# A change to a kernel

A Trainium2 kernel in raw Bass. Each change is traced through the code before it is run; then its result is given, and at the end why.

## The inputs

From the reference program:

~~~python
kernel_name = 'mk_gnn_preln_d2_gnn_r32_e559c8'
~~~

The reference program's inputs, by name, type and shape:

~~~text
x: float32 [512, 1024]
src: int32 [8192]
dst: int32 [8192]
edge_weight: float32 [8192]
L0_gnn_W_hh: float32 [2048, 1024]
L0_gnn_b_hh: float32 [1024]
L0_gnn_W_oo: float32 [2048, 1024]
L0_gnn_b_oo: float32 [1024]
L0_gnn_W_ho: float32 [2048, 1024]
L0_gnn_b_ho: float32 [1024]
L0_gnn_W_a: float32 [1024, 1]
L0_gnn_b_a: float32 [1]
L0_gnn_W_hn: float32 [2048, 1024]
L0_gnn_b_hn: float32 [1024]
L0_gnn_W_on: float32 [2048, 1024]
L0_gnn_b_on: float32 [1024]
L1_gnn_W: float32 [1024, 1024]
L1_gnn_b: float32 [1024]
~~~

## The kernel

This version passes the check below. Parts that the changes do not touch are left out, as marked.

~~~python
from contextlib import ExitStack
import concourse.bass as bass
from concourse import mybir
from concourse.alu_op_type import AluOpType as ALU
ACT = mybir.ActivationFunctionType
AX = mybir.AxisListType
F32, F32R, BF16, F16 = mybir.dt.float32, mybir.dt.float32r, mybir.dt.bfloat16, mybir.dt.float16
F8, U8, I32 = mybir.dt.float8e4, mybir.dt.uint8, mybir.dt.int32
P = 128
EPS = 1e-5
TINY = 1e-30
BIG = float(2 ** 20)
MARK = 64.0
MARK_F8 = 2.0
TILE_HH, TILE_OO = 2, 12
BLOCK_H = 1
def tile_order(T):
    first = 16
    runs = [(0, first, T - first)]
    runs.append((T - first, TILE_OO, first - TILE_OO))
    runs.append((T - TILE_OO, TILE_HH, TILE_OO - TILE_HH))
    runs.append((T - TILE_HH, 0, TILE_HH))
    return runs
class Step:
    def __init__(self, eng, sem):
        self.eng, self.sem, self.n = eng, sem, 0
    def __call__(self, ins):
        self.n += 1
        ins.then_inc(self.sem, 1)
        self.eng.wait_ge(self.sem, self.n)
def build(nc, x, src, dst, edge_w, W_hh, b_hh, W_oo, b_oo, W_ho, b_ho, W_a, b_a, W_hn, b_hn, W_on, b_on,
          W_1, b_1, out):
    N, D = x.shape
    E = src.shape[0]
    B, K, T = N // P, D // P, E // P
    H = D // 2
    CT = 8
    NC = T // CT
    CE = CT * P
    RUNS = tile_order(T)
    TE = T - TILE_HH
    kind_of = lambda i: 0 if i < T - TILE_OO else 1
    kinds = [(W_ho, b_ho), (W_oo, b_oo)]
    UNITS = 2 * len(kinds)
    C_TOP = K * UNITS
    C_HH = C_TOP + 2 * K
    C_BOT = C_HH + 2 * K
    C_L1 = C_BOT + 2 * K
    C_END = C_L1 + K
# ... lines 50 to 62 left out
    with ExitStack() as ctx:
        place = [(nc.sbuf_base + 31) // 32 * 32]
        size = {F32: 4, F32R: 4, I32: 4, BF16: 2, F16: 2, U8: 1}
        def sb(name, shape, dt, over=None):
            n = size[dt]
            for d in shape[1:]:
                n *= d
            at = place[0] if over is None else over
            t = nc.alloc_sbuf_tensor_at(name, shape, dt, offset=at)
            if over is None:
                place[0] += (n + 31) // 32 * 32
                assert place[0] <= nc.sbuf_usable_end, (name, place[0])
            return t, at
        def sem(name):
            return ctx.enter_context(nc.semaphore(name))
        banks = ctx.enter_context(nc.psum_tensor("banks", [P, 8 * H], F32))
        bank = [banks[:, i * H:(i + 1) * H] for i in range(8)]
        xf, at = sb("xf", [P, B, D], F32)
        STAGE = 8
        stage, _ = sb("stage", [P, STAGE, H], F32, over=at)
        fT_hi, _ = sb("fT_hi", [P, K, N], F32R)
        fT_lo, _ = sb("fT_lo", [P, K, N], F32R)
        SLOTS = 4
# ... lines 86 to 89 left out
        RING = 4
# ... lines 91 to 99 left out
        ROWS, REPS = 5, 6
# ... lines 101 to 104 left out
        h_edge, at = sb("h_edge", [P, 2, TILE_HH, D], F32)
        adj, _ = sb("adj", [P, B, N], F32, over=at)
        wa_rep, _ = sb("wa_rep", [P, D], F32)
        bias, at = sb("bias", [P, 2, D], F32)
# ... lines 109 to 115 left out
        nibble, _ = sb("nibble", [1, T // 8, 4], F32, over=at_e + 3 * T // 2 * 4)
        ident, _ = sb("ident", [P, P], F32)
        node_no, _ = sb("node_no", [P, N], F16)
        zeros, _ = sb("zeros", [P, P], BF16)
# ... lines 120 to 146 left out
        deg_out, _ = sb("deg_out", [P, B], F32)
        wsum, _ = sb("wsum", [P, B], F32)
        w_out, _ = sb("w_out", [P, B], F32)
        f_dst, _ = sb("f_dst", [P, B], F32)
        f_src, _ = sb("f_src", [P, B], F32)
        rden, _ = sb("rden", [P, B], F32)
        mx, _ = sb("mx", [P, B], F32)
        mrest, _ = sb("mrest", [P, B], F32)
        mpart, _ = sb("mpart", [P, B, 3], BF16)
        table = [[nc.dram_tensor(f"table{k}{s}", [N, D], F32, kind="Internal").ap() for s in range(2)]
                 for k in range(3)]
        h_row = nc.dram_tensor("h_row", [N, D], F32, kind="Internal").ap()
        lift_row = nc.dram_tensor("lift_row", [NC, CT, P], F32, kind="Internal").ap()
        h_out = sem("h_out"); hh_in = [[sem(f"hh_in{side}{r}") for r in range(TILE_HH)] for side in range(2)]; hhT_ready = sem("hhT_ready"); hh_hi_done = sem("hh_hi_done"); hh_lo_done = sem("hh_lo_done"); hh_logits = sem("hh_logits"); h_back = sem("h_back")
        words_ready = sem("words_ready"); x_in = [sem(f"x_in{b}") for b in range(B)]
        ids_in = sem("ids_in"); wa_in = sem("wa_in")
        dst_in = [sem(f"dst_in{s}") for s in range(REPS)]
        bias_in = [sem(f"bias_in{s}") for s in range(2)]
        w_in = [sem(f"w_in{s}") for s in range(SLOTS)]
        stored = [sem(f"stored{s}") for s in range(STAGE)]
        row_in = [sem(f"row_in{s}") for s in range(ROWS)]
        hi_done = sem("hi_done"); lo_done = sem("lo_done"); chunk_used = sem("chunk_used")
        bank_done = sem("bank_done"); evac = sem("evac")
        consts = sem("consts"); own = sem("dve_step"); consts2 = sem("pool_consts_own")
        idsf_ready = sem("idsf_ready"); idsT_ready = sem("idsT_ready"); ids_ready = sem("ids_ready")
        var_ready = sem("var_ready"); rstd_ready = sem("rstd_ready")
        h_pre = sem("h_pre"); h_ready = sem("h_ready"); hT_ready = sem("hT_ready")
        fT_hi_done = sem("fT_hi_done"); fT_lo_done = sem("fT_lo_done")
        member_done = sem("member_done"); count_done = sem("count_done"); edge_done = sem("edge_done")
        lift_ready = sem("lift_ready"); lift_out = sem("lift_out"); lift_in = sem("lift_in"); max_done = sem("max_done")
        pair_ready = sem("pair_ready"); odd_ready = sem("odd_ready"); even_ready = sem("even_ready"); own_act = sem("act_step"); adj_done = sem("adj_done"); adj_full = sem("adj_full")
        adj_ready = sem("adj_ready"); adjT_done = sem("adjT_done"); adjwT_ready = sem("adjwT_ready")
        wsum_ready = sem("wsum_ready"); wdeg_ready = sem("wdeg_ready"); fac_ready = sem("fac_ready")
        mpart_ready = sem("mpart_ready"); me_done = sem("me_done"); arg_ready = sem("arg_ready"); ex_ready = sem("ex_ready")
        adjT_hi_done = sem("adjT_hi_done"); adjT_lo_done = sem("adjT_lo_done")
        hn_hi_done = sem("hn_hi_done"); hn_lo_done = sem("hn_lo_done")
        z_done = sem("z_done"); x_again = sem("x_again")
        x2_step = sem("x2_step"); t_ready = sem("t_ready"); out_ready = sem("out_ready")
        out_stored = sem("out_stored")
        TOP, HH, BOT, L1 = UNITS, UNITS + 1, UNITS + 2, UNITS + 3
        first_chunk = {TOP: C_TOP, HH: C_HH, BOT: C_BOT, L1: C_L1}
        done_before = {TOP: 7 * UNITS, HH: 7 * UNITS + 6, BOT: 7 * UNITS + 9, L1: 7 * UNITS + 15}
        def bank_ready(eng, unit, j):
            first, before = first_chunk.get(unit, K * unit), done_before.get(unit, 7 * unit)
            if unit == BOT:
                if j in (1, 7):
                    eng.wait_ge(chunk_used, first + (K if j == 1 else 2 * K))
                else:
                    eng.wait_ge(bank_done, before + max(j, 1))
            elif unit == TOP:
                if j in (1, 7):
                    eng.wait_ge(chunk_used, first + (2 * K if j == 1 else K))
                else:
                    eng.wait_ge(bank_done, before + (j - 1 if j > 1 else 6))
            elif j == (3 if unit == HH else 7):
                eng.wait_ge(chunk_used, first + (2 * K if unit == HH else K))
            else:
                eng.wait_ge(bank_done, before + j + 1)
        MIX = 48
        EDGES_BY = [0] * C_BOT
        for c in range(20, C_BOT):
# ... lines 208 to 211 left out
            elif c < C_HH:
                n = 30 + min(c - 35, 10)
            else:
                n = min(40 + (c - C_HH + 1) // 2, MIX)
            EDGES_BY[c] = n
        LIFT_AFTER = (24, 28, 33, 38, 46, C_HH + 15)
        SEND_AFTER = (26, 30, 34, 40, 47, C_HH + 15)
        FETCH_AFTER = (27, 31, 36, 42, C_HH, C_HH + 15)
        MAX_AFTER = (29, 34, 38, 45, C_HH + 8)
        def pairs_after(i):
            return range(2 * i, 2 * i + 2) if i < TE - MIX - 1 else range(2 * i, T // 2)
        SP_LIFT = 6
        def send_lift(eng, c):
            eng.wait_ge(lift_ready, c + 1)
            for a in range(0, P, 32):
                eng.dma_start(lift_row[c, :, a:a + 32], liftT[a:a + CT, c % 2, :]).then_inc(lift_out, 16)
        def fetch_lift(eng, c):
            eng.wait_ge(lift_out, 16 * 4 * (c + 1))
            eng.wait_ge(count_done, 2 * B)
            if c >= 1:
                eng.wait_ge(max_done, B * c)
            eng.dma_start(lift[:, :], lift_row[c].rearrange("t p -> (t p)").partition_broadcast(P)).then_inc(lift_in, 16)
        block = ctx.enter_context(nc.Block())
        AB = ((0, 0), (0, 1), (1, 0))
        fT, wS, hn, adjT = (fT_hi, fT_lo), (w_hi, w_lo), (hn_hi, hn_lo), (adjT_hi, adjT_lo)
        @block.sync
        def _(sp):
            for b in range(B):
                sp.dma_start(xf[:, b, :], x[b * P:(b + 1) * P, :]).then_inc(x_in[b], 16)
            for a, arr in enumerate((src, dst, edge_w)):
                tgt = ids_row[:, a, :] if a < 2 else ids_rowf[:, a, :]
                for i0, t0, n in RUNS:
                    sp.dma_start(tgt[i0:i0 + n], arr[t0 * P:(t0 + n) * P].rearrange("(t p) -> t p", p=P)).then_inc(ids_in, 16)
            def load(c):
                if c >= SLOTS:
                    sp.wait_ge(lo_done, c - SLOTS + 1)
                sp.dma_start(w_raw[:, c % SLOTS, :], chunk_rows(c)).then_inc(w_in[c % SLOTS], 16)
            def load_bias(n, vec):
                sp.dma_start(bias[:, n % 2, :], vec.partition_broadcast(P)).then_inc(bias_in[n % 2], 16)
            LEAD = 7
# ... lines 252 to 257 left out
            sp.wait_ge(h_ready, B)
            sp.dma_start(h_row.rearrange("(b p) d -> p b d", p=P), xf[:, :, :]).then_inc(h_out, 16)
            for c in range(SLOTS, K + LEAD):
                load(c)
# ... lines 262 to 297 left out
        def _(pool):
            pool.memset(ident[:, :], 0.0).then_inc(consts2, 1)
            pool.iota(node_no[:, :], [[1, N]], base=0, channel_multiplier=0,
                      allow_small_or_imprecise_dtypes=True).then_inc(consts, 1)
# ... lines 302 to 310 left out
            def power(n, dst_t, src_t, ready, done):
                pool.wait_ge(ready, n)
                pool.tensor_tensor(dst_t[:, :], src_t[:, :], nhalf[:, :], ALU.pow).then_inc(done, 1)
            power(1, rstd, veps, var_ready, rstd_ready)
            pool.wait_ge(ids_ready, 1)
            def fetch(i):
                kind, slot = kind_of(i), i % ROWS
                if i >= ROWS:
                    pool.wait_ge(edge_done, i - ROWS + 1)
                for side in range(2):
                    pool.indirect_dma_start(out=rows[:, slot, side, :], out_offset=None, in_=table[kind][side],
                                            in_offset=bass.IndirectOffsetOnAxis(ap=ids_i[:, side, i:i + 1], axis=0)
                                            ).then_inc(row_in[slot], 16)
            def tables_stored(kind):
                for s in range(STAGE):
                    pool.wait_ge(stored[s], 16 * 2 * (kind + 1))
# ... lines 327 to 340 left out
            for pair in range(T // 2):
                pool.wait_ge(adj_done, T // 2 + pair - (RING - 1))
                t = 2 * pair
                pool.tensor_scalar(pick_src[pair % RING][:, 0, :], node_no[:, :], ids_f[:, 0, t:t + 1], None,
                                   ALU.is_equal).then_inc(even_ready, 1)
            for n in range(B):
                power(2 + n, rstd, veps, var_ready, rstd_ready)
        @block.scalar
        def _(act):
            def dst_rep_load(c):
                i0 = c * CT
                for p0, t0, n in RUNS:
                    a, z = max(i0, p0), min(i0 + CT, p0 + n)
                    if a < z:
                        t = t0 + a - p0
                        act.dma_start(dst_rep[:, c % REPS, (a - i0) * P:(z - i0) * P],
                                      dst[t * P:(t + z - a) * P].partition_broadcast(P)).then_inc(dst_in[c % REPS], 16)
            def hi(c):
                act.wait_ge(w_in[c % SLOTS], 16 * (c // SLOTS + 1))
                if c >= 4:
                    act.wait_ge(chunk_used, c - 3)
                act.activation(w_hi[:, c % 4, :], w_raw[:, c % SLOTS, :], ACT.Copy).then_inc(hi_done, 1)
            hi(0)
            for b in range(B):
                act.wait_ge(h_pre, b + 1)
                act.activation(xf[:, b, :], xf[:, b, :], ACT.Relu).then_inc(h_ready, 1)
            hi(1)
            for f in range(K):
                act.wait_ge(hT_ready, f + 1)
                act.activation(fT_hi[:, f, :], bank[f][:, :], ACT.Copy).then_inc(fT_hi_done, 1)
            hi(2)
            for c in range(REPS):
                dst_rep_load(c)
            hi(3)
            def evacuate(u):
                if u == 0:
                    act.wait_ge(h_out, 16)
                for j in range(8):
                    e = 8 * u + j
                    bank_ready(act, u, j)
                    if e >= STAGE:
                        act.wait_ge(stored[e % STAGE], 16 * (e // STAGE))
                    act.activation(stage[:, e % STAGE, :], bank[j][:, :], ACT.Copy).then_inc(evac, 1)
            def count_nodes(half, b):
                act.wait_ge(member_done, (half + 1) * NC // 2)
                if half or b:
                    act.wait_ge(count_done, half * B + b)
                act.activation(tally[:, :], member[:, b, half * (E // 2):(half + 1) * (E // 2)], ACT.Copy,
                               accum_out=count[:, b, half:half + 1]).then_inc(count_done, 1)
            def high_of_edges(side):
                for g in range(K // 2):
                    act.wait_ge(hhT_ready, side * (K // 2) + g + 1)
                    act.activation(fT_hi[:, 2 * g:2 * g + 2, side * 2 * P:(side + 1) * 2 * P],
                                   bank[4 + g].rearrange("p (f e) -> p f e", f=2), ACT.Copy).then_inc(hh_hi_done, 1)
            sends = {after: c for c, after in enumerate(SEND_AFTER)}
            fetches = {after: c for c, after in enumerate(FETCH_AFTER)}
# ... lines 397 to 418 left out
            def pick(pair, tiles, first_pair):
                slot = pair % RING
                if first_pair + pair >= RING:
                    act.wait_ge(adj_done, first_pair + pair - (RING - 1))
                for r in tiles:
                    t = pair * 2 + r
                    act.activation(pick_src[slot][:, r, :].bitcast(F16), node_no[:, :], ACT.Abs, bias=ids_f[:, 0, t:t + 1],
                                   scale=-1.0).then_inc(own_act, 1)
                    mine[0] += 1
                act.wait_ge(own_act, mine[0])
                part = pick_src[slot][:, tiles[0]:2, :]
                act.activation(part, part.bitcast(F16), ACT.Relu, bias=ones_f[:, 0:1], scale=-1.0).then_inc(odd_ready, 1)
            for pair in range(T // 2):
                if pair == 0:
                    act.wait_ge(hh_logits, TILE_HH)
                pick(pair, (0, 1), 0)
            EARLY = 3
            for pair in range(EARLY):
                pick(pair, (1,), T // 2)
            act.wait_ge(arg_ready, 1)
            act.activation(ex[:, :], me[:, :], ACT.Exp, scale=-1.0).then_inc(ex_ready, 1)
            for s in range(B):
                act.wait_ge(adjT_done, s + 1)
                act.activation(adjwT[:, s, :], bank[4 + s][:, :], ACT.Copy).then_inc(adjwT_ready, 1)
            for pair in range(EARLY, T // 2):
                pick(pair, (1,), T // 2)
                if pair % CT == CT - 1:
                    act.wait_ge(h_back, 16)
                    b = pair // CT
                    act.activation(hn_hi[:, b, :], hf[:, b, :], ACT.Copy).then_inc(hn_hi_done, 1)
            for s in range(B):
                act.wait_ge(adjT_done, B + s + 1)
                act.activation(adjT_hi[:, s, :], bank[4 + s][:, :], ACT.Copy).then_inc(adjT_hi_done, 1)
            for c in range(C_BOT, C_BOT + 4):
                hi(c)
            for f in range(K):
                act.wait_ge(z_done, f + 1)
                act.activation(fT_hi[:, f, :], bank[f][:, :], ACT.Copy).then_inc(fT_hi_done, 1)
            act.wait_ge(adjwT_ready, B)
            for s in range(B):
                act.activation(adjT_hi[:, s, :], adjwT[:, s, :], ACT.Copy).then_inc(adjT_hi_done, 1)
            for c in range(C_BOT + 4, C_L1):
                hi(c)
            for b in range(B):
                act.wait_ge(h_pre, B + b + 1)
                act.activation(hn_hi[:, b, :], hf[:, b, :], ACT.Relu).then_inc(hn_hi_done, 1)
            for c in range(C_L1, C_L1 + 4):
                hi(c)
            for f in range(K):
                act.wait_ge(z_done, K + f + 1)
                act.activation(fT_hi[:, f, :], bank[f][:, :], ACT.Copy).then_inc(fT_hi_done, 1)
            for c in range(C_L1 + 4, C_END):
                hi(c)
        @block.vector
        def _(dve):
            step = Step(dve, own)
            def build_member(c, b):
                if b == 0:
                    dve.wait_ge(dst_in[c % REPS], 16 * dst_loads(c))
                ins = dve.tensor_scalar(member[:, b, c * CE:(c + 1) * CE], dst_rep[:, c % REPS, :],
                                        node_id[:, b:b + 1], MARK, ALU.is_equal, ALU.mult)
                if b == B - 1:
                    ins.then_inc(member_done, 1)
            def dst_loads(c):
                total = 0
                for cc in range(c % REPS, c + 1, REPS):
                    for p0, t0, n in RUNS:
                        total += max(cc * CT, p0) < min(cc * CT + CT, p0 + n)
                return total
            def norm_stats(blocks, arrived=None):
                for b in blocks:
                    if arrived is not None:
                        dve.wait_ge(arrived[b], 16)
                    for n in range(2):
                        ins = dve.bn_stats(stats[:, b, n, :], xf[:, b, n * H:(n + 1) * H])
                    step(ins)
                    ins = dve.bn_aggr(mv[:, b, :], stats[:, b, :, :])
                    step(ins)
            def lo(c):
                dve.wait_ge(hi_done, c + 1)
                if c >= 4:
                    dve.wait_ge(chunk_used, c - 3)
                dve.tensor_tensor(w_lo[:, c % 4, :], w_raw[:, c % SLOTS, :], w_hi[:, c % 4, :].bitcast(F32), ALU.subtract
                                  ).then_inc(lo_done, 1)
            norm_stats(range(B), x_in)
            dve.tensor_scalar(veps[:, :], mv[:, :, 1], EPS, None, ALU.add).then_inc(var_ready, 1)
            lo(0)
            dve.wait_ge(rstd_ready, 1)
            for b in range(B):
                dve.tensor_scalar(xf[:, b, :], xf[:, b, :], mv[:, b, 0:1], rstd[:, b:b + 1], ALU.subtract,
                                  ALU.mult).then_inc(h_pre, 1)
            dve.wait_ge(ids_in, 16 * 3 * len(RUNS))
            step(dve.tensor_copy(ids_rowf[:, 0:2, :], ids_row[:, 0:2, :]))
            dve.wait_ge(consts, 6)
            block_no = ids_row[:, 0, :].bitcast(F32)
            step(dve.tensor_scalar(block_no, ids_rowf[:, 1, :], float(P), None, ALU.is_ge))
            for b in range(2, B):
                step(dve.scalar_tensor_tensor(block_no, ids_rowf[:, 1, :], float(b * P), block_no, ALU.is_ge, ALU.add))
            dve.tensor_reduce(tile_lo[:, 0:1], block_no, AX.X, ALU.min)
            dve.tensor_reduce(tile_lo[:, 1:2], block_no, AX.X, ALU.max).then_inc(idsf_ready, 1)
            dve.wait_ge(idsT_ready, 1)
            step(dve.tensor_copy(ids_f[:, :, :], bank[K - 1][:, 0:3 * T].rearrange("p (a t) -> p a t", a=3)))
            dve.tensor_copy(ids_i[:, :, :], ids_f[:, 0:2, :]).then_inc(ids_ready, 1)
            for k, op in enumerate((ALU.min, ALU.max)):
                step(dve.tensor_reduce(pair_row[:, k, :], bank[K - 1][0:1, (3 + k) * T:(4 + k) * T].rearrange(
                    "o (p r) -> o p r", r=2), AX.X, op))
            for k in range(4):
                ins = dve.memset(nibble[:, :, k:k + 1], float(16 ** k))
            step(ins)
            step(dve.scalar_tensor_tensor(pair_row[:, 2, :], pair_row[:, 1, :], 4.0, pair_row[:, 0, :], ALU.mult, ALU.add))
            step(dve.tensor_tensor(nibble[:, :, :], nibble[:, :, :], pair_row[:, 2, :].rearrange("o (w k) -> o w k", k=4),
                                   ALU.mult))
            step(dve.tensor_reduce(pair_row[:, 0, 0:T // 8], nibble[:, :, :], AX.X, ALU.add))
            dve.tensor_copy(pair_word[:, :], pair_row[:, 0, 0:T // 8]).then_inc(words_ready, 1)
            def split3(parts, whole, n):
                src_ap = whole
                for k in range(3):
                    step(dve.tensor_copy(part16[:, :], src_ap))
                    step(dve.tensor_copy(parts[:, k, :], part16[:, :]))
                    if k < 2:
                        step(dve.tensor_tensor(rest[:, :], src_ap, parts[:, k, :], ALU.subtract))
                        src_ap = rest[:, :]
# ... lines 541 to 544 left out
            def edge(i):
                r = i % ROWS
                dve.wait_ge(row_in[r], (i // ROWS + 1) * 32)
                step(dve.tensor_tensor(rows[:, r, 0, :], rows[:, r, 0, :], rows[:, r, 1, :], ALU.add))
                dve.scalar_tensor_tensor(rows[:, r, 0, :], rows[:, r, 0, :], 0.0, wa_rep[:, :], ALU.max, ALU.mult,
                                         accum_out=logit[:, i:i + 1]).then_inc(edge_done, 1)
            def lift_chunk(c):
                a, z = c * CT, (c + 1) * CT
                dve.wait_ge(edge_done, min(z, TE))
                if c == NC - 1:
                    dve.wait_ge(hh_logits, TILE_HH)
                step(dve.tensor_scalar(lb[:, a:z], logit[:, a:z], ba_rep[:, 0:1], None, ALU.add))
                step(dve.tensor_scalar(lifted[:, c % 2, 0:CT], lb[:, a:z], BIG, None, ALU.add))
                if c >= 2:
                    dve.wait_ge(lift_out, 16 * 4 * (c - 1))
                dve.transpose(liftT[:, c % 2, :], lifted[:, c % 2, :]).then_inc(lift_ready, 1)
            def chunk_max(c):
                dve.wait_ge(lift_in, 16 * (c + 1))
                for b in range(B):
                    if c or b:
                        dve.wait_ge(max_done, B * c + b)
                    dve.tensor_tensor_reduce(masked[:, :], lift[:, :], member[:, b, c * CE:(c + 1) * CE], 1.0 / MARK, 0.0,
                                             ALU.mult, ALU.max, cmax[:, b, c:c + 1]).then_inc(max_done, 1)
            def evacuate(u):
                kind = u // 2
                dve.wait_ge(bias_in[kind % 2], 16 * (kind // 2 + 1))
                for j in range(8):
                    e = 8 * u + j
                    bank_ready(dve, u, j)
                    dve.wait_ge(stored[e % STAGE], 16 * (e // STAGE))
                    n = j % 2
                    dve.tensor_tensor(stage[:, e % STAGE, :], bank[j][:, :], bias[:, kind % 2, n * H:(n + 1) * H],
                                      ALU.add).then_inc(evac, 1)
            for c in range(1, 4):
                lo(c)
# ... lines 580 to 585 left out
            def keep_top(banks):
                for j in banks:
                    m, n = j // 2, j % 2
                    bank_ready(dve, TOP, j)
                    dve.tensor_tensor(xf[:, m, n * H:(n + 1) * H], bank[j][:, :],
                                      bias[:, 0 if m < BLOCK_H else 1, n * H:(n + 1) * H], ALU.add).then_inc(evac, 1)
            def low_of_edges(side):
                for g in range(K // 2):
                    dve.wait_ge(hh_hi_done, side * (K // 2) + g + 1)
                    part = (slice(None), slice(2 * g, 2 * g + 2), slice(side * 2 * P, (side + 1) * 2 * P))
                    dve.tensor_tensor(fT_lo[part], bank[4 + g].rearrange("p (f e) -> p f e", f=2),
                                      fT_hi[part].bitcast(F32), ALU.subtract).then_inc(hh_lo_done, 1)
# ... lines 598 to 600 left out
            for c in range(4, C_BOT):
# ... lines 602 to 605 left out
                for i in range(done, EDGES_BY[c]):
                    edge(i)
                done = max(done, EDGES_BY[c])
                if c == 19:
                    evacuate(1)
                if c == 35:
                    evacuate(3)
                    dve.wait_ge(count_done, 2 * B)
                    step(dve.tensor_reduce(deg_in[:, :], count[:, :, :], AX.X, ALU.add))
                if c == C_TOP + 11:
                    dve.wait_ge(bias_in[1], 32)
# ... lines 617 to 630 left out
            for r in range(TILE_HH):
                for n in range(2):
                    bank_ready(dve, HH, 2 * r + n)
                    ins = dve.tensor_tensor(h_edge[:, 0, r, n * H:(n + 1) * H], bank[2 * r + n][:, :],
                                            bias[:, 0, n * H:(n + 1) * H], ALU.add)
                step(ins)
                dve.scalar_tensor_tensor(h_edge[:, 0, r, :], h_edge[:, 0, r, :], 0.0, wa_rep[:, :], ALU.max, ALU.mult,
                                         accum_out=logit[:, TE + r:TE + r + 1]).then_inc(hh_logits, 1)
            def spread(word, pair, parts, first_pair):
# ... lines 640 to 643 left out
                with dve.Fori(lo_b, hi_b + 1) as b:
                    for r in range(2):
                        t = pair * 2 + r
                        dve.scalar_tensor_tensor(pick_dst[slot][:, r, :, bass.ds(b * P, P)],
                                                 node_no[:, None, bass.ds(b * P, P)].broadcast_to([P, 3, P]),
                                                 ids_f[:, 1, t:t + 1], parts[:, :, t:t + 1].broadcast_to([P, 3, P]),
                                                 ALU.is_equal, ALU.mult)
                dve.memset(pair_end[:, first_pair + pair:first_pair + pair + 1], 0.0).then_inc(pair_ready, 1)
            words = [dve.value_load(pair_word[0:1, q:q + 1], min_val=0, max_val=16 ** 4 - 1) for q in range(T // 8)]
# ... lines 653 to 662 left out
            dve.wait_ge(max_done, B * NC)
            step(dve.tensor_reduce(mx[:, :], cmax[:, :, :], AX.X, ALU.max))
            left = mx
            for k in range(3):
                ins = dve.tensor_copy(mpart[:, :, k], left[:, :])
                if k == 2:
                    ins.then_inc(mpart_ready, 1)
                else:
                    step(ins)
                    step(dve.tensor_tensor(mrest[:, :], left[:, :], mpart[:, :, k], ALU.subtract))
                    left = mrest
            dve.wait_ge(adj_full, 1)
            for b in range(B):
                ins = dve.tensor_reduce(wsum[:, b:b + 1], bank[b][:, :], AX.X, ALU.add)
            step(ins)
            step(dve.tensor_scalar(wsum[:, :], wsum[:, :], TINY, None, ALU.max))
            step(dve.tensor_scalar(deg_in[:, :], deg_in[:, :], 1.0 / MARK, 1.0, ALU.mult, ALU.max))
            step(dve.tensor_tensor(mrest[:, :], wsum[:, :], deg_in[:, :], ALU.mult))
            dve.tensor_copy(wsum[:, :], mrest[:, :]).then_inc(wsum_ready, 1)
            sums = bank[4][:, 0:4 * B].rearrange("p (b k) -> p b k", k=4)
            step(dve.tensor_scalar(deg_out[:, :], sums[:, :, 0], 1.0, None, ALU.max))
            step(dve.tensor_reduce(mrest[:, :], sums[:, :, 1:4], AX.X, ALU.add))
            step(dve.tensor_scalar(mrest[:, :], mrest[:, :], TINY, None, ALU.max))
            dve.tensor_tensor(w_out[:, :], mrest[:, :], deg_out[:, :], ALU.mult).then_inc(wdeg_ready, 1)
            dve.wait_ge(fac_ready, 1)
            for b in range(B):
                dve.tensor_scalar(adj[:, b, :], bank[b][:, :], f_dst[:, b:b + 1], None, ALU.mult).then_inc(adj_ready, 1)
            dve.wait_ge(me_done, 1)
            step(dve.tensor_reduce(me[:, :], bank[5][:, 0:3 * T].rearrange("p (t k) -> p t k", k=3), AX.X, ALU.add))
            step(dve.tensor_scalar(rest[:, :], me[:, :], 1.0 / MARK_F8, -BIG, ALU.mult, ALU.add))
            dve.tensor_tensor(me[:, :], rest[:, :], lb[:, :], ALU.subtract).then_inc(arg_ready, 1)
            dve.wait_ge(ex_ready, 1)
            split3(e_part, ex[:, :], T)
            for b in range(B):
                for q in range(2 * b, 2 * b + 2):
                    for k in range(4):
                        spread(words[q], q * 4 + k, e_part, T // 2)
                dve.wait_ge(hn_hi_done, b + 1)
                dve.tensor_tensor(hn_lo[:, b, :], hf[:, b, :], hn_hi[:, b, :].bitcast(F32), ALU.subtract
                                  ).then_inc(hn_lo_done, 1)
            dve.wait_ge(adj_full, 2)
            for b in range(B):
                ins = dve.tensor_reduce(wsum[:, b:b + 1], bank[b][:, :], AX.X, ALU.add)
            step(ins)
            step(dve.tensor_scalar(wsum[:, :], wsum[:, :], TINY, None, ALU.max))
            step(dve.reciprocal(rden[:, :], wsum[:, :]))
            for b in range(B):
                dve.tensor_scalar(adj[:, b, :], bank[b][:, :], rden[:, b:b + 1], None, ALU.mult).then_inc(adj_ready, 1)
            def low_of(dst_t, s, psum, hi_t, hi_sem, hi_n, done):
                dve.wait_ge(hi_sem, hi_n)
                dve.tensor_tensor(dst_t[:, s, :], psum, hi_t[:, s, :].bitcast(F32), ALU.subtract).then_inc(done, 1)
            for s in range(B):
                low_of(adjT_lo, s, bank[4 + s][:, :], adjT_hi, adjT_hi_done, s + 1, adjT_lo_done)
            for c in range(C_BOT, C_BOT + 4):
                lo(c)
            for f in range(K):
                low_of(fT_lo, f, bank[f][:, :], fT_hi, fT_hi_done, K + f + 1, fT_lo_done)
            for s in range(B):
                low_of(adjT_lo, s, adjwT[:, s, :], adjT_hi, adjT_hi_done, B + s + 1, adjT_lo_done)
            for c in range(C_BOT + 4, C_L1 - 4):
                lo(c)
            dve.wait_ge(x_again, 16 * B)
            dve.wait_ge(fac_ready, 2)
            def second_x(m):
                for n in range(2):
                    j, a, z = 2 * m + n, n * H, (n + 1) * H
                    bank_ready(dve, BOT, j)
                    step(dve.tensor_tensor(xf[:, m, a:z], bank[j][:, :], xf[:, m, a:z], ALU.add))
                    dve.scalar_tensor_tensor(xf[:, m, a:z], xf[:, m, a:z], 0.0, hf[:, m, a:z], ALU.max,
                                             ALU.add).then_inc(x2_step, 1)
                dve.wait_ge(x2_step, 2 * m + 2)
                norm_stats((m,))
            def root(m):
                dve.tensor_scalar(veps[:, :], mv[:, :, 1], EPS, None, ALU.add).then_inc(var_ready, 1)
            def second_h(m):
                dve.wait_ge(rstd_ready, 2 + m)
                step(dve.tensor_tensor(rstd[:, m:m + 1], rstd[:, m:m + 1], f_src[:, m:m + 1], ALU.mult))
                dve.tensor_scalar(hf[:, m, :], xf[:, m, :], mv[:, m, 0:1], rstd[:, m:m + 1], ALU.subtract,
                                  ALU.mult).then_inc(h_pre, 1)
            def second_h_lo(m):
                dve.wait_ge(hn_hi_done, B + m + 1)
                dve.scalar_tensor_tensor(hn_lo[:, m, :], hf[:, m, :], 0.0, hn_hi[:, m, :].bitcast(F32), ALU.max,
                                         ALU.subtract).then_inc(hn_lo_done, 1)
            second_x(0)
            root(0)
            for c in range(C_L1 - 4, C_L1):
                lo(c)
            second_h(0)
            for m in range(1, B):
                second_x(m)
                root(m)
                second_h_lo(m - 1)
                second_h(m)
            second_h_lo(B - 1)
            for c in range(C_L1, C_L1 + 4):
# ... lines 758 to 763 left out
            for j in range(8):
                m, n = j // 2, j % 2
                a, z = n * H, (n + 1) * H
                bank_ready(dve, L1, j)
                step(dve.tensor_tensor(out_stage[:, j, :], bank[j][:, :], bias[:, 1, a:z], ALU.add))
                dve.scalar_tensor_tensor(out_stage[:, j, :], out_stage[:, j, :], 0.0, xf[:, m, a:z], ALU.max,
                                         ALU.add).then_inc(out_ready, 1)
        @block.tensor
        def _(pe):
            pe.wait_ge(consts, 6)
            pe.wait_ge(idsf_ready, 1)
            for a in range(3):
                ins = pe.transpose(bank[K - 1][:, a * T:(a + 1) * T], ids_rowf[:, a, :], ident[0:T, 0:T])
            for k in range(2):
                ins = pe.transpose(bank[K - 1][0:1, (3 + k) * T:(4 + k) * T], tile_lo[:, k:k + 1], ident[0:T, 0:T])
            ins.then_inc(idsT_ready, 1)
            for b in range(B):
                pe.wait_ge(h_ready, b + 1)
                for f in range(K - 1):
                    ins = pe.transpose(bank[f][:, b * P:(b + 1) * P], xf[:, b, f * P:(f + 1) * P], ident[:, :])
                    if b == B - 1:
                        ins.then_inc(hT_ready, 1)
            pe.wait_ge(words_ready, 1)
            pe.wait_ge(ids_ready, 1)
            for b in range(B):
                ins = pe.transpose(bank[K - 1][:, b * P:(b + 1) * P], xf[:, b, (K - 1) * P:K * P], ident[:, :])
            ins.then_inc(hT_ready, 1)
            def chunk(c, k, slot, banks, evac_wait, first=False):
                pe.wait_ge(lo_done, c + 1)
                for j in banks:
                    if first and k == 0:
                        pe.wait_ge(fT_lo_done, j + 1)
                    if k == 0 and evac_wait is not None:
                        pe.wait_ge(evac, evac_wait + (j + 1))
                    m, n = j // 2, j % 2
                    for p, (a, b) in enumerate(AB):
                        ins = pe.matmul(bank[j][:, :], fT[a][:, k, m * P:(m + 1) * P],
                                        wS[b][:, slot, n * H:(n + 1) * H],
                                        start=(k == 0 and p == 0), stop=(k == K - 1 and p == 2))
                    if k == K - 1 and j != banks[-1]:
                        ins.then_inc(bank_done, 1)
                ins.then_inc(chunk_used, 1)
            ALL = range(8)
            for k in range(K):
                chunk(k, k, k % 4, ALL, None, first=True)
            with pe.Fori(1, UNITS) as u:
                for k in range(K):
# ... lines 811 to 815 left out
            def transpose_edges(side):
                for r in range(TILE_HH):
                    pe.wait_ge(hh_in[side][r], 16)
                for g in range(K // 2):
                    if side == 0:
                        pe.wait_ge(evac, 8 * UNITS + g + 3)
                    else:
                        pe.wait_ge(hh_lo_done, g + 1)
                    for i in range(2):
                        for r in range(TILE_HH):
                            f = 2 * g + i
                            ins = pe.transpose(bank[4 + g][:, (2 * i + r) * P:(2 * i + r + 1) * P],
                                               h_edge[:, side, r, f * P:(f + 1) * P], ident[:, :])
                    ins.then_inc(hhT_ready, 1)
            transpose_edges(0)
            pe.wait_ge(evac, 8 * UNITS + 8)
            for k in range(2 * K):
# ... lines 833 to 837 left out
                for j in range(2 * TILE_HH):
                    r, n = j // 2, j % 2
                    for p, (a, b) in enumerate(AB):
                        ins = pe.matmul(bank[j][:, :], fT[a][:, k % K, (2 * side + r) * P:(2 * side + r + 1) * P],
                                        wS[b][:, k % 4, n * H:(n + 1) * H],
                                        start=(k == 0 and p == 0), stop=(k == 2 * K - 1 and p == 2))
                    if k == 2 * K - 1 and j < 2 * TILE_HH - 1:
                        ins.then_inc(bank_done, 1)
                ins.then_inc(chunk_used, 1)
            def adj_clear():
                for b in range(B):
                    pe.matmul(bank[b][:, :], zeros[:, :], node_no[:, :], start=True, stop=True)
                pe.matmul(bank[4][:, 0:4 * B], zeros[:, :], node_no[:, 0:4 * B], start=True, stop=True)
            def adj_close(deg):
                if deg:
                    pe.matmul(bank[4][:, 0:4 * B], zeros[:, :], node_no[:, 0:4 * B], start=False, stop=True,
                              skip_group_check=True)
                for b in range(B):
                    ins = pe.matmul(bank[b][:, :], zeros[:, :], node_no[:, :], start=False, stop=True,
                                    skip_group_check=True)
                ins.then_inc(adj_full, 1)
            def adj_sum(first_pair, deg):
                for pair in range(T // 2):
                    k, slot = pair % 4, pair % RING
                    word = words[pair // 4]
                    lo, hi = pe.snap((word >> (4 * k)) & 3), pe.snap((word >> (4 * k + 2)) & 3)
                    pe.wait_ge(pair_ready, first_pair + pair + 1)
                    pe.wait_ge(odd_ready, first_pair + pair + 1)
                    if not deg:
                        pe.wait_ge(even_ready, pair + 1)
                    if deg:
                        for r in range(2):
                            for b in range(B):
                                pe.matmul(bank[4][:, 4 * b:4 * b + 4], pick_src[slot][:, r, b * P:(b + 1) * P],
                                          w_col[:, 2 * pair + r, :], start=False, stop=True, skip_group_check=True)
                    with pe.Fori(lo, hi + 1) as b:
                        for r in range(2):
                            for p in range(3):
                                pe.matmul(banks[:, bass.ds(b * H, H)], pick_dst[slot][:, r, p, bass.ds(b * P, P)],
                                          pick_src[slot][:, r, :], start=False, stop=True, skip_group_check=True)
                    pe.matmul(bank[4][:, 0:B], zeros[:, :], node_no[:, 0:B], start=False, stop=True,
                              skip_group_check=True).then_inc(adj_done, 1)
            def transpose_adj(n):
                for b in range(B):
                    pe.wait_ge(adj_ready, n + b + 1)
                for s in range(B):
                    for b in range(B):
                        ins = pe.transpose(bank[4 + s][:, b * P:(b + 1) * P], adj[:, b, s * P:(s + 1) * P], ident[:, :])
                    ins.then_inc(adjT_done, 1)
            words = [pe.value_load(pair_word[0:1, q:q + 1], min_val=0, max_val=16 ** 4 - 1) for q in range(T // 8)]
            pe.wait_ge(hh_logits, TILE_HH)
            pe.wait_ge(hh_lo_done, K)
            adj_clear()
            adj_sum(0, True)
            adj_close(True)
            pe.wait_ge(mpart_ready, 1)
            for t in range(T):
                for b in range(B):
                    ins = pe.matmul(bank[5][:, 3 * t:3 * t + 3], member[:, b, t * P:(t + 1) * P].bitcast(F8), mpart[:, b, :],
                                    start=(b == 0), stop=(b == B - 1))
            ins.then_inc(me_done, 1)
            pe.wait_ge(arg_ready, 1)
            pe.wait_ge(wdeg_ready, 1)
            transpose_adj(0)
            pe.wait_ge(adjwT_ready, B)
            adj_clear()
            adj_sum(T // 2, False)
            adj_close(False)
            transpose_adj(B)
            def features(order, n_adj, n_hn, first_layer):
                for i, s in enumerate(order):
                    pe.wait_ge(adjT_lo_done, n_adj + (s + 1 if i == 0 or n_adj == 0 else B))
                    pe.wait_ge(hn_lo_done, n_hn + i + 1)
                    for f in range(K):
                        if i == 0 and first_layer and f >= 4:
                            pe.wait_ge(adjT_lo_done, f - 3)
                        if i == 0 and not first_layer:
                            pe.wait_ge(x2_step, f + 1)
                        for p, (a, b) in enumerate(AB):
                            ins = pe.matmul(bank[f][:, :], hn[a][:, s, f * P:(f + 1) * P], adjT[b][:, s, :],
                                            start=(i == 0 and p == 0), stop=(i == B - 1 and p == 2))
                        if i == B - 1:
                            ins.then_inc(z_done, 1)
            def products(c0, blocks):
                banks = range(2 * blocks[0], 2 * blocks[-1] + 2)
                for k in range(K // 2):
                    chunk(c0 + k, k, k % 4, banks, None)
                for m in blocks:
                    for k in range(K // 2, K):
                        if m == blocks[0]:
                            pe.wait_ge(lo_done, c0 + k + 1)
                        for n in range(2):
                            for p, (a, b) in enumerate(AB):
                                ins = pe.matmul(bank[2 * m + n][:, :], fT[a][:, k, m * P:(m + 1) * P],
                                                wS[b][:, k % 4, n * H:(n + 1) * H],
                                                start=False, stop=(k == K - 1 and p == 2))
                            if k == K - 1 and 2 * m + n != banks[-1]:
                                ins.then_inc(bank_done, 1)
                        if m == blocks[-1]:
                            ins.then_inc(chunk_used, 1)
            features(range(B), 0, 0, True)
            pe.wait_ge(fT_lo_done, 2 * K)
            for k in range(K):
                chunk(C_BOT + k, k, k % 4, range(2), None)
            products(C_BOT + K, range(BLOCK_H, B))
            pe.wait_ge(adjT_lo_done, 2 * B)
# ... lines 944 to 946 left out
_INS = ["x", "src", "dst", "edge_weight", "L0_gnn_W_hh", "L0_gnn_b_hh", "L0_gnn_W_oo", "L0_gnn_b_oo", "L0_gnn_W_ho",
        "L0_gnn_b_ho", "L0_gnn_W_a", "L0_gnn_b_a", "L0_gnn_W_hn", "L0_gnn_b_hn", "L0_gnn_W_on", "L0_gnn_b_on",
        "L1_gnn_W", "L1_gnn_b"]
def kernel(**inputs):
# ... lines 951 to 956 left out
    for name in _INS:
        a = _np.ascontiguousarray(inputs[name])
        arrays[f"in_{name}_dram"] = a
        args.append(nc.dram_tensor(f"in_{name}_dram", a.shape, _mybir.dt.from_np(a.dtype), kind="ExternalInput").ap())
    out = nc.dram_tensor("out_0_dram", inputs["x"].shape, _mybir.dt.float32, kind="ExternalOutput").ap()
# ... lines 962 to 965 left out
~~~

## The check

Each version is built for the chip and then run in the instruction-level simulator with its race detector on. The run must end, and the outputs must be finite and agree with the reference within bounds. A version can fail by a data race, a semaphore race, a deadlock, NaN or inf, wrong values, a read of memory that it has not written, or a refusal by the build. The simulator fills memory that was never written with NaN and refuses most reads of bytes that still belong to an earlier tile.

## Change 1, to the kernel above

~~~diff
--- before.py
+++ after.py
@@ -175,7 +175,7 @@
         member_done = sem("member_done"); count_done = sem("count_done"); edge_done = sem("edge_done")
         lift_ready = sem("lift_ready"); lift_out = sem("lift_out"); lift_in = sem("lift_in"); max_done = sem("max_done")
         pair_ready = sem("pair_ready"); odd_ready = sem("odd_ready"); even_ready = sem("even_ready"); own_act = sem("act_step"); adj_done = sem("adj_done"); adj_full = sem("adj_full")
-        adj_ready = sem("adj_ready"); adjT_done = sem("adjT_done"); adjwT_ready = sem("adjwT_ready")
+        adj_ready = sem("adj_ready"); even_out = sem("even_out"); odd_out = sem("odd_out"); den_read = sem("den_read"); rden_ready = sem("rden_ready"); adjT_done = sem("adjT_done"); adjwT_ready = sem("adjwT_ready")
         wsum_ready = sem("wsum_ready"); wdeg_ready = sem("wdeg_ready"); fac_ready = sem("fac_ready")
         mpart_ready = sem("mpart_ready"); me_done = sem("me_done"); arg_ready = sem("arg_ready"); ex_ready = sem("ex_ready")
         adjT_hi_done = sem("adjT_hi_done"); adjT_lo_done = sem("adjT_lo_done")
@@ -446,6 +446,9 @@
                     act.wait_ge(h_back, 16)
                     b = pair // CT
                     act.activation(hn_hi[:, b, :], hf[:, b, :], ACT.Copy).then_inc(hn_hi_done, 1)
+            act.wait_ge(adj_full, 2)
+            for b in (1, 3):
+                act.activation(adj[:, b, :], bank[b][:, :], ACT.Copy).then_inc(odd_out, 1)
             for s in range(B):
                 act.wait_ge(adjT_done, B + s + 1)
                 act.activation(adjT_hi[:, s, :], bank[4 + s][:, :], ACT.Copy).then_inc(adjT_hi_done, 1)
@@ -701,13 +704,14 @@
                 dve.tensor_tensor(hn_lo[:, b, :], hf[:, b, :], hn_hi[:, b, :].bitcast(F32), ALU.subtract
                                   ).then_inc(hn_lo_done, 1)
             dve.wait_ge(adj_full, 2)
+            for b in (0, 2):
+                dve.tensor_copy(adj[:, b, :], bank[b][:, :]).then_inc(even_out, 1)
             for b in range(B):
                 ins = dve.tensor_reduce(wsum[:, b:b + 1], bank[b][:, :], AX.X, ALU.add)
-            step(ins)
+                ins.then_inc(den_read, 1)
+            dve.wait_ge(den_read, B)
             step(dve.tensor_scalar(wsum[:, :], wsum[:, :], TINY, None, ALU.max))
-            step(dve.reciprocal(rden[:, :], wsum[:, :]))
-            for b in range(B):
-                dve.tensor_scalar(adj[:, b, :], bank[b][:, :], rden[:, b:b + 1], None, ALU.mult).then_inc(adj_ready, 1)
+            dve.reciprocal(rden[:, :], wsum[:, :]).then_inc(rden_ready, 1)
             def low_of(dst_t, s, psum, hi_t, hi_sem, hi_n, done):
                 dve.wait_ge(hi_sem, hi_n)
                 dve.tensor_tensor(dst_t[:, s, :], psum, hi_t[:, s, :].bitcast(F32), ALU.subtract).then_inc(done, 1)
@@ -723,11 +727,13 @@
                 lo(c)
             dve.wait_ge(x_again, 16 * B)
             dve.wait_ge(fac_ready, 2)
+            dve.wait_ge(rden_ready, 1)
             def second_x(m):
                 for n in range(2):
                     j, a, z = 2 * m + n, n * H, (n + 1) * H
                     bank_ready(dve, BOT, j)
-                    step(dve.tensor_tensor(xf[:, m, a:z], bank[j][:, :], xf[:, m, a:z], ALU.add))
+                    step(dve.scalar_tensor_tensor(xf[:, m, a:z], bank[j][:, :], rden[:, m:m + 1], xf[:, m, a:z], ALU.mult,
+                                                  ALU.add))
                     dve.scalar_tensor_tensor(xf[:, m, a:z], xf[:, m, a:z], 0.0, hf[:, m, a:z], ALU.max,
                                              ALU.add).then_inc(x2_step, 1)
                 dve.wait_ge(x2_step, 2 * m + 2)
@@ -877,9 +883,9 @@
                                           pick_src[slot][:, r, :], start=False, stop=True, skip_group_check=True)
                     pe.matmul(bank[4][:, 0:B], zeros[:, :], node_no[:, 0:B], start=False, stop=True,
                               skip_group_check=True).then_inc(adj_done, 1)
-            def transpose_adj(n):
+            def transpose_adj():
                 for b in range(B):
-                    pe.wait_ge(adj_ready, n + b + 1)
+                    pe.wait_ge(adj_ready, b + 1)
                 for s in range(B):
                     for b in range(B):
                         ins = pe.transpose(bank[4 + s][:, b * P:(b + 1) * P], adj[:, b, s * P:(s + 1) * P], ident[:, :])
@@ -898,17 +904,24 @@
             ins.then_inc(me_done, 1)
             pe.wait_ge(arg_ready, 1)
             pe.wait_ge(wdeg_ready, 1)
-            transpose_adj(0)
+            transpose_adj()
             pe.wait_ge(adjwT_ready, B)
             adj_clear()
             adj_sum(T // 2, False)
             adj_close(False)
-            transpose_adj(B)
+            for b in range(B):
+                pe.wait_ge(odd_out if b % 2 else even_out, b // 2 + 1)
+                for s in range(B):
+                    ins = pe.transpose(bank[4 + s][:, b * P:(b + 1) * P], adj[:, b, s * P:(s + 1) * P], ident[:, :])
+                    if b == B - 1:
+                        ins.then_inc(adjT_done, 1)
             def features(order, n_adj, n_hn, first_layer):
                 for i, s in enumerate(order):
                     pe.wait_ge(adjT_lo_done, n_adj + (s + 1 if i == 0 or n_adj == 0 else B))
                     pe.wait_ge(hn_lo_done, n_hn + i + 1)
                     for f in range(K):
+                        if i == 0 and first_layer and f < 4:
+                            pe.wait_ge(den_read, f + 1)
                         if i == 0 and first_layer and f >= 4:
                             pe.wait_ge(adjT_lo_done, f - 3)
                         if i == 0 and not first_layer:
~~~

### Trace

1. The diff, hunk by hunk.
- Hunk 1: four new semaphores, `even_out`, `odd_out`, `den_read`, `rden_ready`.
- Hunk 2 (ScalarE): after `adj_full` reaches 2, copies `bank[1]` and `bank[3]` into `adj[:, 1, :]` and `adj[:, 3, :]`; increments `odd_out`.
- Hunk 3 (VectorE): copies `bank[0]` and `bank[2]` into `adj`, incrementing `even_out`; the four `wsum` reduces each increment `den_read`; the scaling of `adj` by `rden` and the last four `adj_ready` increments go; the reciprocal increments `rden_ready`.
- Hunk 4 (VectorE): waits on `rden_ready`; `second_x` multiplies `bank[j]` by `rden[:, m:m + 1]` before adding `xf`.
- Hunk 5 (TensorE): `transpose_adj` loses its offset argument.
- Hunk 6 (TensorE): the second transpose runs block by block on `odd_out`/`even_out` into banks 4 to 7; `features` waits on `den_read` for f < 4.

2. Sizes. `bank[f]` is used for f in range(K) and there are 8 banks, `for j in range(8)` has m = j // 2, so B = 4, N = 512, K = 8, D = 1024, H = 512. Each `bank[i]` is 512 fp32 columns, 2 KiB, one whole PSUM bank over all 128 partitions. `bank[b]` for b = 0..3 holds the second adjacency after `adj_close(False)`.

3. The release point. `adj_close` ends with `ins.then_inc(adj_full, 1)`; the first call gives 1, the second gives 2. ScalarE now has `act.wait_ge(adj_full, 2)` and VectorE keeps `dve.wait_ge(adj_full, 2)`. Both are released by the same increment, and both are ordered after the TensorE writes of banks 0 to 3, since the Trainium skill, "TensorE: Matmul & The Clock Gate", states that matmuls complete in program order. The write-then-read edge is closed for both readers.

4. Who reads which bank after that point.
- ScalarE: b = 1 reads `bank[1]` (`odd_out` 1), b = 3 reads `bank[3]` (`odd_out` 2).
- VectorE: copy of `bank[0]` (`even_out` 1), copy of `bank[2]` (`even_out` 2), then `for b in range(B)` the reduce of `bank[0]`, `bank[1]`, `bank[2]`, `bank[3]` (`den_read` 1 to 4).
So banks 1 and 3 have two readers on two engines.

5. Is the VectorE reduce of `bank[1]` ordered against the ScalarE copy of `bank[1]`? VectorE's lines between `dve.wait_ge(adj_full, 2)` and `dve.wait_ge(den_read, B)` hold no wait at all. `odd_out` is waited on only by TensorE: `pe.wait_ge(odd_out if b % 2 else even_out, b // 2 + 1)`. In the other direction, ScalarE has only `act.wait_ge(adj_full, 2)` before its copies; `den_read` is waited on by VectorE and TensorE alone. An indirect chain would need a VectorE wait on a TensorE or ScalarE increment made after the copies; the first such wait is `adjT_hi_done` in `low_of`, which comes after the reduces. The two accesses are unordered, for bank 1 and again for bank 3.

6. Does read against read count? The Trainium skill, "PSUM — Partial Sum Buffer", states that two engines on one bank and quadrant at once raise a collision error, a ScalarE read with a VectorE read included, and that colliding reads mostly return wrong data. Both reads here cover the whole bank on all four quadrants. The passing code shows the same care elsewhere: `low_of` has `dve.wait_ge(hi_sem, hi_n)` before VectorE reads a bank that ScalarE has read, and the old code had VectorE as the sole reader of banks 0 to 3 at this point. The missing order is present on every schedule; an actual overlap in time depends on pace, with ScalarE reaching `bank[3]` second and VectorE reaching `bank[1]` third and `bank[3]` sixth. This is a PSUM bank conflict.

7. Writes into `adj` against its earlier reader, `transpose_adj()`. Those TensorE reads precede `pe.wait_ge(adjwT_ready, B)`, which follows `adjT_done` 4, and that precedes `adj_close(False)`. Waiting for `adj_full` 2 covers them for both engines. The alias `h_edge` was finished before `pe.wait_ge(hh_logits, TILE_HH)`. The two engines write disjoint blocks of `adj`.

8. The new transposes. b = 0 waits `even_out` 1, b = 1 `odd_out` 1, b = 2 `even_out` 2, b = 3 `odd_out` 2; each matches the copy that writes `adj[:, b, :]`. At b = 3, s = 0..3 take `adjT_done` from 4 to 5, 6, 7, 8, and ScalarE waits `B + s + 1` = 5..8 for `bank[4 + s]`, whose four column blocks are all written by then. Earlier readers of banks 4 to 7 were the `adjwT` copies, covered by `adjwT_ready`. Counts agree.

9. Deadlock? ScalarE issues all `pick` calls and `hn_hi` copies before `act.wait_ge(adj_full, 2)`, and `adj_sum` needs only those, `even_ready` and `pair_ready`, whose producers precede VectorE's own wait on `adj_full`. `odd_out` then arrives before ScalarE waits on `adjT_done`. The remaining `adj_ready` waits are 1..4, met by the first four increments. No cycle forms.

10. Overwrite of banks 0 to 3 by `features`. At i = 0, f = 0..3, `pe.wait_ge(den_read, f + 1)` covers the reduce of `bank[f]`; the copies are covered by the `even_out` and `odd_out` waits earlier in TensorE's stream. The `adjT_lo_done` wait at the top of the loop also follows the reduces on VectorE. That hazard is closed.

11. VectorE's own chain. `dve.wait_ge(den_read, B)` replaces `step(ins)` before the max on `wsum`; the step on the max precedes the reciprocal; `dve.wait_ge(rden_ready, 1)` precedes the first pointer read of `rden`. `Step` counts its own calls, so two removed steps shift nothing. The new `scalar_tensor_tensor` takes one PSUM tensor, an fp32 SBUF pointer scalar and one SBUF tensor, all from partition 0, with an SBUF output: legal for VectorE.

12. Values. The old result for destination block m was (A·rden row-scaled)·hn·W. `features` produces z transposed with destination nodes along columns, and the BOT products return destination nodes to partitions in `bank[2m + n]`. Scaling row p by `rden[p, m]` commutes with both matmuls, and the BOT group starts at `start=(k == 0 and p == 0)`, so the bank holds only that term. The second layer uses `adjwT`, untouched. Unnormalised entries are sums of `ex`, the exponential of logit minus the node maximum, so they are bounded; an empty row gives 0 × 1e30 = 0, finite. The body of `spread` and `chunk_rows` is partly left out and is not relied on.

13. Weighing. Semaphore counts, aliasing, operand legality and arithmetic close in steps 7 to 12. The one open fault is in steps 5 and 6: ScalarE's reads of `bank[1]` and `bank[3]` and VectorE's reduces of the same banks, both released by `adj_full` 2, with nothing between them. The Trainium skill does not say whether the simulator's detector judges by missing order or by overlap in time, nor whether it counts read against read, which leaves some room for a pass. The forecast is a data race in the form of a PSUM bank conflict, first on `bank[1]`.

Verdict before the run: it fails with a data race (chance of passing: 17 in 100).

### Result

The version failed with a data race.

~~~text
PsumBankConflict: PSUM bank conflict (core 0): Activation READ(banks) and the earlier DVE READ(banks) both use PSUM bank 1, partitions 0-31, and nothing orders them: the earlier instruction is DVE instruction #646 and engine Activation is only synchronized with DVE instructions through #641.
Prior Instruction I-4822 : DVE TensorReduce out=[dt.float32@wsum_116_set+1:[[4, 128], [1, 1]]] in=[dt.float32@banks_set+512:[[4096, 128], [1, 512]]] op=AluOpType.add axis=AxisListType.X  update:S[den_read]++1
Current Instruction I-1646 : ACT Activation wait:S[adj_full]>=2 out=[dt.float32@adj_75_set+512:[[2048, 128], [1, 512]]] in=[dt.float32@banks_set+512:[[4096, 128], [1, 512]], 0, 1, 0] func=ActivationFunctionType.Copy  update:S[odd_out]++1
~~~

## Trying a fix

Steps 5 and 6 found this fault: DVE #646 is the `den_read` reduce of `bank[1]`, the Activation READ is the `odd_out` copy, and Activation is synchronized with DVE only through #641. `bank[3]` has the same gap. Each odd reduce has to wait for its copy.

~~~diff
--- before.py
+++ after.py
@@ -708,4 +708,6 @@
                 dve.tensor_copy(adj[:, b, :], bank[b][:, :]).then_inc(even_out, 1)
             for b in range(B):
+                if b % 2:
+                    dve.wait_ge(odd_out, b // 2 + 1)
                 ins = dve.tensor_reduce(wsum[:, b:b + 1], bank[b][:, :], AX.X, ALU.add)
                 ins.then_inc(den_read, 1)
~~~

`odd_out` 1 completes the copy of `bank[1]` and 2 that of `bank[3]`, so each VectorE reduce follows the ScalarE read. ScalarE reaches both copies without needing `den_read`, so no cycle forms, and `even_out` still precedes the new waits. TensorE's bank reuse stays covered by `den_read`. The remaining risk is a second fault in the deferred scaling or in left-out lines; the printed arithmetic and counts speak for a pass. Chance of passing: 88 in 100.

The patched version passed the check.

The run confirms that the patched version passes, bank 3 included; it was not run on a chip. The patch cures the fault and keeps the split evacuation and the deferred scaling. It gives up the freedom of the reduces of `bank[1]` and `bank[3]` to start before ScalarE's copies, and holds `bank[2]`'s reduce behind `odd_out` 1. ScalarE could instead wait on `den_read` 2 and 4 before its copies; that version was not run.

## Why change 1 failed

The rule is that two engines on one PSUM bank and quadrant need an order, reads included; it comes from the message and from the PSUM page that step 6 names. Before the change VectorE was the sole reader of banks 0 to 3 at this point.

A chip would be harmed whenever the reads overlap in time: that page reports a collision error, status 1004, and mostly wrong data for colliding readers (not run for this kernel).

The trace in hindsight. The forecast was right. Step 5 decided it by finding no wait in either direction, and step 6 supplied the read-against-read rule. One count in step 6 is false: VectorE reaches `bank[1]` fourth, not third, after the copies of `bank[0]` and `bank[2]` and the reduce of `bank[0]`. The slip does not touch the missing order. Step 9 is wrong to place the producers of `even_ready` before VectorE's wait on `adj_full`: the printed increment is in the GpSimd stream, whose waits in that loop are on `adj_done`. No cycle follows from that. The result settles both doubts of step 13: the detector counts read against read, and it judges by missing order ("nothing orders them"). The pair on `bank[3]` was not reported, and the patched version orders it too. Step 7's alias claim and step 12's value argument rest partly on left-out lines; the patched version leaves the unscaled copies into `adj` and the later scaling by `rden` as the change made them, and its pass supports step 12 in the simulator.

To carry over. When PSUM evacuation is split between ScalarE and VectorE by bank, list every remaining reader of each bank after the shared wait, reductions included. Two engines reading one bank and quadrant need an order between them, by a direct semaphore wait or by a chain of waits, even though neither writes.
